# A change to a kernel

A Trainium2 kernel in raw Bass. Each change is traced through the code before it is run; then its result is given, and at the end why.

## The inputs

The reference program's inputs, by name, type and shape:

~~~text
L0_attn_x: float32 [16, 512, 128]
L0_attn_k1: float32 [16, 128]
L0_attn_k2: float32 [16, 128]
L0_attn_k3: float32 [16, 128]
L0_attn_a1: float32 [16, 64, 1]
L0_attn_a2: float32 [16, 64, 1]
L0_attn_b1: float32 [16, 64, 1]
L0_attn_b2: float32 [16, 64, 1]
L0_attn_c: float32 [16, 64, 1]
L0_attn_value_weight: float32 [16, 128, 64]
L0_attn_output_weight: float32 [16, 128, 64]
L0_ffn_Wr: float32 [128, 8]
L0_ffn_br: float32 [8]
L0_ffn_W1: float32 [8, 128, 256]
L0_ffn_b1: float32 [8, 256]
L0_ffn_W2: float32 [8, 256, 128]
L0_ffn_b2: float32 [8, 128]
L1_attn_Wqkv: float32 [384, 128]
L1_attn_Wout: float32 [128, 128]
L1_attn_Wpos: float32 [16, 4]
L1_attn_coeffs: float32 [4, 101]
L1_ffn_gate_w: float32 [8, 128]
L1_ffn_shared_gate: float32 [256, 128]
L1_ffn_shared_up: float32 [256, 128]
L1_ffn_shared_down: float32 [128, 256]
L1_ffn_r_gate: float32 [8, 256, 128]
L1_ffn_r_up: float32 [8, 256, 128]
L1_ffn_r_down: float32 [8, 128, 256]
~~~

## The kernel

This version passes the check below. Parts that the changes do not touch are left out, as marked.

~~~python
from collections import deque
from contextlib import ExitStack
import concourse.bass as bass
from concourse import mybir
F32 = mybir.dt.float32
BF16 = mybir.dt.bfloat16
U32 = mybir.dt.uint32
I32 = mybir.dt.int32
ALU = mybir.AluOpType
ACT = mybir.ActivationFunctionType
AX = mybir.AxisListType.X
P = 128
NB, N, W = 16, 512, 128
T = N // P
H, A = 16, 64
HA = H * A
SP_ = 64
E = 8
FH = 256
TAPS, RES, NF = 101, 64, 4
HD = W // H
DELTA = 2 * T - 1
UPAD = 2 * P
# ... lines 24 to 28 left out
BLOCK = 2 * P
BLOCKS = NB * N // BLOCK + E - 1
WB = FH + FH // P + FH // P * W + W
WD = 2 * FH + FH // P * W
# ... lines 33 to 38 left out
class Step:
    def __init__(self, b, half, par, mod=2):
        self.b, self.half, self.par, self.mod = b, half, par, mod
    def back(self, n=1):
        s = self
        for _ in range(n):
            s = Step(s.b - 1, s.half if s.par else s.half - 1, (s.par - 1) % s.mod, s.mod)
        return s
    def ahead(self):
        last = self.par == self.mod - 1
        return Step(self.b + 1, self.half + 1 if last else self.half, (self.par + 1) % self.mod, self.mod)
def at(b, mod=2):
    return Step(b, b // mod, b % mod, mod)
def steps(i, first, mod=2):
    return [Step(i * mod + (first + j), i + first // mod, j, mod) for j in range(mod)]
def need(eng, sem, n):
    if not (isinstance(n, int) and n <= 0):
        eng.wait_ge(sem, n)
# ... lines 57 to 59 left out
    def __init__(self, eng, sem, passed=None):
        self.eng, self.sem, self.passed = eng, sem, passed
        self.start, self.n, self.i, self.per = 0, 0, None, 0
    def did(self, ins):
        ins.then_inc(self.sem, 1)
        self.n += 1
    def wait(self, alone=False):
# ... lines 67 to 80 left out
    own.wait(alone=True)
# ... lines 82 to 85 left out
def norm_apply(v, src, dst, mv, rstd_ready, rstd, n, done):
    v.wait_ge(rstd_ready, n)
    for t in range(T):
        ins = v.tensor_scalar(dst[:, t, :], src[:, t, :], mv[:, t, 0:1], rstd[:, t:t + 1], ALU.subtract, ALU.mult)
# ... lines 90 to 97 left out
    own.wait(alone=True)
# ... lines 99 to 122 left out
def attention_one(nc, g, keep):
    io, sem = g.io, g.sem
    with ExitStack() as ctx:
        def sb(name, shape, dt=F32):
            return ctx.enter_context(nc.sbuf_tensor(name, shape, dt))
        bank = [ctx.enter_context(nc.psum_tensor(f"a_bank{i}", [P, 512], F32)) for i in range(6)]
        base_ps = ctx.enter_context(nc.psum_tensor("a_base", [P, HA], F32))
        v_ps, t_ps, misc, y_ps = bank[0:2], bank[2:4], bank[4], bank[5]
# ... lines 131 to 134 left out
        before_ps = misc[:, 0:T * E].rearrange("p (t e) -> p t e", t=T)
        total_ps = misc[:, T * E:2 * T * E].rearrange("p (t e) -> p t e", t=T)
        sel_ps = misc[:, 2 * T * E:3 * T * E].rearrange("p (t e) -> p t e", t=T)
        wk = sb("wk", [P, 3 * H])
        wv = sb("wv", [P, HA])
# ... lines 140 to 142 left out
        xT = [sb(f"xT{i}", [P, T, P]) for i in range(2)]
# ... lines 144 to 174 left out
        first_run = runs[:, 0, :]
# ... lines 176 to 191 left out
        line = sb("line", [H, DELTA * UPAD])
# ... lines 193 to 201 left out
        with nc.Block(no_gpsimd_drain=True) as block:
# ... lines 203 to 268 left out
            def _(pe):
# ... lines 270 to 340 left out
                    pe.wait_ge(sem("lg_read"), upto(s.b + 4))
                    need(pe, sem("count_read"), s.b)
# ... lines 343 to 352 left out
                def route_count(s):
                    pe.wait_ge(sem("oh_ready"), s.b + 1)
                    pe.wait_ge(sem("rsh_ready"), s.b + 1)
                    pe.wait_ge(sem("cbase_read"), upto(s.b + 4))
                    pe.wait_ge(sem("lg_read"), upto(s.b + 5))
                    nc.tensor.matmul(before_ps, keep.tri[:], oh[:], start=True, stop=True)
                    nc.tensor.matmul(total_ps, keep.ones[:], oh[:], start=True, stop=True).then_inc(sem("count_ready"), 1)
# ... lines 360 to 413 left out
            def _(act):
                def phase(k):
                    which, blk = k // SB, k % SB
                    need(act, sem("sine_ready"), k - 3)
                    nc.scalar.activation(ph[k % 4][:], pos[:], ACT.Identity, bias=turns[:, 2 + which, blk:blk + 1],
                                         scale=turns[:, which, blk:blk + 1]).then_inc(sem("phase_ready"), 1)
# ... lines 420 to 435 left out
                def front_own(s, t, half):
# ... lines 437 to 441 left out
                    for k in range(H // 2):
                        h = H // 2 * half + k
                        ins = nc.scalar.activation(dst[:, h * A:(h + 1) * A], v_ps[half][:, k * A:(k + 1) * A],
# ... lines 445 to 451 left out
                def back_apply(s):
# ... lines 453 to 455 left out
                    for t in range(T):
                        ins = nc.scalar.activation(x1[s.par][:, t, :], xr[:, t, :], ACT.Identity, bias=shift[:, t:t + 1],
                                                   scale=rstd[:, t:t + 1])
# ... lines 459 to 503 left out
            def _(pool):
# ... lines 505 to 522 left out
                    pool.wait_ge(sem("lg_read"), s.b + 1)
# ... lines 524 to 544 left out
                def route_one(s):
# ... lines 546 to 549 left out
                    need(pool, sem("count_read"), s.b)
                    apart(pool, sem("pool_passed"))
                    for t in range(T):
                        ins = nc.gpsimd.tensor_scalar(oh[:, t, :], keep.iota[:], idxf[:, t:t + 1], None, ALU.is_equal)
                    ins.then_inc(sem("oh_ready"), 1)
                def route_scatter(s, t):
                    if t == 0:
                        pool.wait_ge(sem("slot_ready"), s.b + 1)
                        pool.wait_ge(sem("rows_clear"), 16 * (s.b + 1))
                        apart(pool, sem("pool_passed"))
                    pool.indirect_dma_start(
                        out=io["xs_d"], out_offset=bass.IndirectOffsetOnAxis(ap=slot[s.par][:, t:t + 1], axis=0),
                        in_=x1[s.par][:, t, :], in_offset=None).then_inc(sem(f"scat{s.par}"), 16)
# ... lines 563 to 593 left out
            def _(dve):
# ... lines 595 to 600 left out
                def line_piece(k):
# ... lines 602 to 604 left out
                    elif k == 1:
                        dve.wait_ge(sem("table_ps"), 2)
                        v.tensor_copy(levels[:], misc[0:RES, 0:H]).then_inc(sem("table_sb"), 1)
                    else:
                        c = k - 2
                        dve.wait_ge(sem("line_ps"), c + 1)
                        v.tensor_copy(line[:, c * C4:(c + 1) * C4], t_ps[c % 2][0:H, 0:C4]).then_inc(sem("line_ready"), 1)
# ... lines 612 to 626 left out
                def front_clip(s):
                    dve.wait_ge(sem("lg_ready"), s.b + 1)
                    need(dve, sem("ez_ready"), s.b)
                    v.tensor_scalar(z[:], lg_ps, -LIMIT, LIMIT, ALU.max, ALU.min).then_inc(sem("lg_read"), 1)
# ... lines 631 to 668 left out
                def back_norm(s):
                    dve.wait_ge(sem("y_ready"), 4 * s.b + 4)
                    dve.wait_ge(sem(f"xtok_in{s.par}"), 16 * s.half + 16)
# ... lines 672 to 684 left out
                def route_choose(s):
# ... lines 686 to 691 left out
                    for t in range(T):
                        ins = v.max_index(idx[:, t, :], top[:, t, :], rl_ps[:, t, :])
                    ins.then_inc(sem("idx_ready"), 1)
                    need(dve, sem("rex_ready"), s.b)
                    v.tensor_tensor(rsh[:], rl_ps, top[:, :, 0:1].to_broadcast([P, T, E]), ALU.subtract).then_inc(sem("rsh_ready"), 1)
                def route_slots(s):
# ... lines 698 to 707 left out
                    v.tensor_tensor(sel[:], sel_ps, oh[:], ALU.mult).then_inc(sem("count_read"), 1)
                def route_put(s):
                    own.did(v.reciprocal(keep.prob[:, bass.ds(T * s.b, T)], rsum[:]))
                    dve.wait_ge(sem("count_read"), s.b + 1)
                    own.did(v.tensor_reduce(keep.slots[:, bass.ds(T * s.b, T)], sel[:], AX, ALU.add))
                    own.wait()
                    need(dve, sem(f"scat{s.par}"), 16 * T * s.half)
                    apart(dve, sem("dve_passed"))
                    v.tensor_copy(slot[s.par][:], keep.slots[:, bass.ds(T * s.b, T)]).then_inc(sem("slot_ready"), 1)
# ... lines 717 to 763 left out
class Plan:
    def __init__(self, nc, ctx, tag, keep):
        def sb(name, shape):
            return ctx.enter_context(nc.sbuf_tensor(f"{tag}_plan_{name}", shape, F32))
        self.nc, self.keep = nc, keep
# ... lines 769 to 772 left out
        v, keep = self.nc.vector, self.keep
# ... lines 774 to 810 left out
def experts(nc, g, keep, tag, src, dst, wall, gated):
    io = g.io
    HIDDEN = (2 if gated else 1) * FH
    CHUNKS = FH // P
# ... lines 815 to 817 left out
    def sem(name):
        return g.sem(f"{tag}_{name}")
    with ExitStack() as ctx:
        def sb(name, shape, dt=F32):
            return ctx.enter_context(nc.sbuf_tensor(f"{tag}_{name}", shape, dt))
        bank = [ctx.enter_context(nc.psum_tensor(f"{tag}_bank{i}", [P, CHUNKS * BLOCK], F32)) for i in range(8)]
# ... lines 824 to 833 left out
        xT = [sb(f"xT{i}", [P, BLOCK]) for i in range(2)]
# ... lines 835 to 840 left out
        def which(eng, table, n, top):
            return eng.value_load(table[0:1, bass.ds(n, 1)], min_val=0, max_val=top)
        def rows_of(name, first):
            return io[name][bass.ds(first, BLOCK), :].rearrange("(p t) w -> p t w", t=TB)
        with nc.Block(no_gpsimd_drain=True) as block:
            @block.sync
            def _(sp):
                def step(s, on):
                    if on[0]:
                        r = which(sp, keep.row, s.b, SPARE)
                        need(sp, sem("turn_ps"), s.b - 3)
# ... lines 852 to 863 stand in the diff
            def _(pool):
                own = Own(pool, sem("pool_own"), sem("pool_passed"))
                g.clear_past()
# ... lines 867 to 869 left out
                def line_split(a):
# ... lines 871 to 874 left out
                    rest = whole[:] if a == 0 else lparts[:, 2]
# ... lines 876 to 879 left out
                def line_spread(n):
# ... lines 881 to 885 left out
                    flat = keep.line[:].rearrange("r h d n -> r (h d n)")
                    src = bass.AP(io["lparts_d"].tensor, a % LINE_PARTS * LINE + first, [[1, ARRAY], [1, past - first]])
                    pool.dma_start(flat[ARRAY * a:ARRAY * (a + 1), first:past], src).then_inc(sem("line_in"), 16)
# ... lines 889 to 914 left out
                own = Own(dve, sem("own"), sem("dve_passed"))
# ... lines 916 to 952 left out
            def _(act):
                def step(s, on):
                    if on[0]:
                        act.wait_ge(sem("turn_ps"), s.b + 1)
                        need(act, sem("hidden_ps"), s.b - 1)
                        nc.scalar.copy(xT[s.par % 2][:], turn_ps[s.par % 2][:, 0:BLOCK]).then_inc(sem("xT_ready"), 1)
                    if on[1]:
# ... lines 960 to 964 left out
                        else:
                            need(act, sem("y_ps"), b.b - 1)
                            for c in range(CHUNKS):
                                ins = nc.scalar.activation(h[b.par % 2][:, c].rearrange("p t n -> p (t n)"),
                                                           h_ps[b.par % 2][:, c * BLOCK:(c + 1) * BLOCK], ACT.Relu,
                                                           bias=w[b.par][:, HIDDEN + c:HIDDEN + c + 1])
                            ins.then_inc(sem("h_ready"), 1)
                loop(step)
            @block.tensor
            def _(pe):
                def step(s, on):
                    if on[0]:
                        pe.wait_ge(sem(f"x_in{s.par}"), 16 * s.half + 16)
# ... lines 978 to 1003 left out
def attention_two(nc, g, keep):
    io = g.io
    G = 4
    GROUPS = H // G
# ... lines 1008 to 1025 left out
    BANKS = 3
    def sem(name):
        return g.sem(f"c_{name}")
    with ExitStack() as ctx:
        def sb(name, shape, dt=F32):
            return ctx.enter_context(nc.sbuf_tensor(f"c_{name}", shape, dt))
        s_ps = [ctx.enter_context(nc.psum_tensor(f"c_s{i}", [P, N], F32)) for i in range(BANKS)]
        u_ps = [ctx.enter_context(nc.psum_tensor(f"c_u{i}", [P, N], F32)) for i in range(BANKS)]
        o_ps = ctx.enter_context(nc.psum_tensor("c_o", [P, N], F32))
# ... lines 1035 to 1042 stand in the diff
        x1 = sb("x1", [P, T, W])
        yb = sb("yb", [P, T, W])
        rows = sb("rows", [P, T], U32)
# ... lines 1046 to 1056 left out
        xT = sb("xT", [P, T, P])
        qk = sb("qk", [P, 2, N])
# ... lines 1059 to 1068 left out
        line = keep.line
# ... lines 1070 to 1073 left out
        x3 = sb("x3", [P, T, W])
        xs = sb("xs", [P, T, W])
# ... lines 1076 to 1081 left out
        counts = sb("counts", [P, 2, T, E])
# ... lines 1083 to 1085 left out
        first_run = sb("first_run", [P, E])
        sig = sb("sig", [P, T])
        score = sb("score", [P, T])
        def split(s, eng, engine, ops):
            for w in range(2):
                eng.wait_ge(sem("qk_taken"), 2 * s.b + w + 1)
                need(eng, sem(f"parts_out{w}"), 16 * s.b)
                for a in range(PARTS - 1):
                    apart(eng, sem("split_passed"))
                    ops.did(engine.tensor_copy(parts[w][:, a], qk[:, w]))
                    ops.wait()
                    dst = qk[:, w] if a == 0 else parts[w][:, 2]
                    ins = engine.tensor_tensor(dst, qk[:, w], parts[w][:, a], ALU.subtract)
                    if a == 0:
                        ops.did(ins)
                        ops.wait()
                    else:
                        ins.then_inc(sem("parts_ready"), 1)
        def stack_rows(eng, s, j, half, st, w, walks):
            part = P * N
            for a in range(PARTS):
                rows = HD * (PARTS if a < PARTS - 1 else PARTS - 1)
                src = bass.AP(io["parts_d"].tensor,
                              (2 * s.par + w) * PARTS * part + (0 if walks else a * part) + (half * PAIRS + j * GP) * N,
                              [[part if walks else 0, rows // HD], [H * N, HD], [1, GP * N]])
                at_row = HALF * half + a * PARTS * HD
# ... lines 1112 to 1117 left out
            return 1 if n == ALL - 1 else n % BANKS
        def freed(s, n):
            last = {0: -4, 1: -1, 2: -2, ALL - 1: ALL - 3}
# ... lines 1121 to 1126 stand in the diff
            def __init__(self, tail, nxt, front):
                self.tail, self.nxt, self.front = tail, nxt, front
        def bodies(body):
# ... lines 1130 to 1132 left out
        with nc.Block(no_gpsimd_drain=True) as block:
            @block.sync
            def _(sp):
# ... lines 1136 to 1147 left out
                def stack(s, j, halves=(0, 1)):
                    if 0 in halves:
# ... lines 1150 to 1152 left out
                        need(sp, sem("u_ps"), ALL * (s.b - 1) + TILES * (j + 1))
# ... lines 1154 to 1164 left out
                def tops_get(s, j):
                    sp.wait_ge(sem("m_out"), 16 * group_of(s, j) + 16)
                    apart(sp, sem("sp_passed"))
                    need(sp, sem("u_ps"), ALL * (s.b - 1) + TILES * (j + 1))
# ... lines 1169 to 1208 left out
                for d, name in ((wq, "wq"), (wk, "wkk"), (wv, "wvv"), (wout, "wout"), (gw, "gw")):
                    sp.dma_start(d[:], io[name]).then_inc(sem("w_in"), 16)
# ... lines 1211 to 1225 left out
                sp.wait_ge(sem("u_ps"), ALL * NB)
                sp.dma_start(keep.wd, io["wd"].rearrange("e p f -> p e f")).then_inc(sem("experts_in"), 16)
# ... lines 1228 to 1233 left out
            def _(pool):
                g.clear_past()
                def gather(s):
# ... lines 1237 to 1239 left out
                    nc.gpsimd.tensor_copy(rows[:], keep.rows[:, bass.ds(T * s.b, T)]).then_inc(sem("rows_ready"), 1)
# ... lines 1241 to 1250 left out
                def tail_power(s):
                    pool.wait_ge(sem("var_ready"), s.b + 1)
                    ops.did(nc.gpsimd.tensor_tensor(rstd[:], ve[:], keep.minus_half[:], ALU.pow))
                    ops.wait()
                    nc.gpsimd.tensor_tensor(shift[:], mv[:, :, 0], rstd[:], ALU.mult).then_inc(sem("rstd_ready"), 1)
                def front_sum(s):
# ... lines 1257 to 1260 left out
                    ops.wait()
                    nc.gpsimd.tensor_tensor(yb[:], yb[:], x1[:], ALU.add).then_inc(sem("front_ready"), 1)
                def front_power(s):
                    pool.wait_ge(sem("front_var_ready"), s.b + 1)
                    ops.did(nc.gpsimd.tensor_tensor(front_rstd[:], front_ve[:], keep.minus_half[:], ALU.pow))
                    ops.wait()
                    nc.gpsimd.tensor_tensor(front_shift[:], front_mv[:, :, 0], front_rstd[:], ALU.mult
                                            ).then_inc(sem("front_rstd_ready"), 1)
                def route_rows(s):
                    pool.wait_ge(sem("score_ready"), s.b + 1)
                    need(pool, sem("scat"), 16 * T * s.b)
                    for t in range(T):
                        ins = nc.gpsimd.tensor_scalar(xs[:, t, :], x3[:, t, :], score[:, t:t + 1], None, ALU.mult)
                    ins.then_inc(sem("xs_ready"), 1)
                def route_slots(s):
                    pool.wait_ge(sem("count_read"), s.b + 1)
                    for t in range(T):
                        src = keep.run[:] if t == 0 else runs[:, t, :]
                        if t == 0:
                            ops.did(nc.gpsimd.tensor_copy(runs[:, 0, :], src))
# ... lines 1281 to 1287 stand in the diff
                    ops.wait()
                    ops.did(nc.gpsimd.tensor_tensor(sel[:, :, 0:4], sel[:, :, 0:4], sel[:, :, 4:8], ALU.add))
                    ops.wait()
                    ops.did(nc.gpsimd.tensor_tensor(sel[:, :, 0:2], sel[:, :, 0:2], sel[:, :, 2:4], ALU.add))
                    ops.wait()
                    ops.did(nc.gpsimd.tensor_tensor(slotf[:], sel[:, :, 0], sel[:, :, 1], ALU.add))
                    ops.wait()
                    nc.gpsimd.tensor_copy(keep.slots[:, bass.ds(T * s.b, T)], slotf[:]).then_inc(sem("slot_ready"), 1)
                    nc.gpsimd.tensor_copy(slot[:], slotf[:]).then_inc(sem("slot_ready"), 1)
                def scatter(s):
                    pool.wait_ge(sem("slot_ready"), 2 * s.b + 2)
                    pool.wait_ge(sem("xs_ready"), s.b + 1)
                    pool.wait_ge(sem("rows_clear"), 16 * (s.b + 1))
                    apart(pool, sem("pool_passed"))
                    for t in range(T):
# ... lines 1303 to 1305 left out
                        pool.indirect_dma_start(
                            out=io["zs_d"], out_offset=bass.IndirectOffsetOnAxis(ap=slot[:, t:t + 1], axis=0),
                            in_=xs[:, t, :], in_offset=None).then_inc(sem("scat"), 16)
# ... lines 1309 to 1311 left out
                def body(s, on):
# ... lines 1313 to 1324 left out
                    if on.front:
                        split(s.ahead().ahead(), pool, nc.gpsimd, ops)
                ops = Own(pool, sem("pool_own"))
# ... lines 1328 to 1332 left out
                selector()
                front_power(at(1))
                split(at(1), pool, nc.gpsimd, ops)
# ... lines 1336 to 1342 stand in the diff
            @block.tensor
            def _(pe):
                def scores(s, n):
# ... lines 1346 to 1358 left out
                def biased(s, n):
# ... lines 1360 to 1367 left out
                    mm.then_inc(sem("u_ps"), 1)
# ... lines 1369 to 1381 left out
                def tops_turn(s, j):
                    pe.wait_ge(sem("top_ready"), ALL * s.b + TILES * (j + 1))
                    nc.tensor.transpose(mT_ps, top_s[j % 2][:], keep.ident[:]).then_inc(sem("m_ps"), 1)
                def out_turn(s, j):
                    pe.wait_ge(sem("o_taken"), group_of(s, j) + 1)
                    for t in range(T):
                        mm = nc.tensor.transpose(tiles[:, t, :], oT[:, t * P:(t + 1) * P], keep.ident[:])
                    mm.then_inc(sem("on_ps"), 1)
                def front_turn(s):
                    pe.wait_ge(sem("x2_ready"), s.b + 1)
                    for t in range(T):
                        mm = nc.tensor.transpose(tiles[:, t, :], x2[s.b % 3][:, t, :], keep.ident[:])
# ... lines 1394 to 1406 stand in the diff
                    for t in range(T):
                        mm = nc.tensor.transpose(tiles[:, t, :], att[:, t].rearrange("p h d -> p (h d)"), keep.ident[:])
                    mm.then_inc(sem("attT_ps"), 1)
                def tail_out(s):
                    pe.wait_ge(sem("attT_ready"), s.b + 1)
                    for t in range(T):
                        mm = nc.tensor.matmul(tiles[:, t, :], xT[:, t, :], wout[:], start=True, stop=True)
# ... lines 1414 to 1424 left out
                def route_count(s):
                    pe.wait_ge(sem("oh_ready"), s.b + 1)
                    nc.tensor.matmul(before_ps, keep.tri[:], oh[:], start=True, stop=True)
                    nc.tensor.matmul(total_ps, keep.ones[:], oh[:], start=True, stop=True).then_inc(sem("count_ready"), 1)
                def others(s, p, on):
                    b = s.b
                    if p == 1:
                        pe.wait_ge(sem("qk_taken"), 2 * b + 4 if on.nxt else 2 * NB)
                        if on.tail:
                            pe.wait_ge(sem("on_read"), GROUPS * b - 1)
# ... lines 1435 to 1438 left out
                    if on.tail and p == 4:
                        pe.wait_ge(sem("m_ready"), group_of(s, 2))
                        pe.wait_ge(sem("v_taken"), b + 2 if on.nxt else NB)
# ... lines 1442 to 1455 left out
                    if p == 16:
                        pe.wait_ge(sem("on_read"), GROUPS * b + 1)
                        tops_turn(s, 3)
# ... lines 1459 to 1461 left out
                    if on.tail and p == 20:
                        pe.wait_ge(sem("on_read"), GROUPS * b + 2)
# ... lines 1464 to 1481 stand in the diff
                        pe.wait_ge(sem("on_read"), GROUPS * b + 3)
                        front_turn(s.ahead().ahead())
                    if on.front and p in (30, 31):
                        front_qk(s.ahead().ahead(), p - 30)
                def body(s, on):
                    for p in range(SLOTS):
# ... lines 1488 to 1491 left out
                        elif on.nxt:
                            scores(s.ahead(), u - ALL)
                            scores(s.ahead(), u - ALL + 1)
# ... lines 1495 to 1500 left out
                        elif on.tail:
                            values(s.back(), SETS - 1, p)
                        others(s, p, on)
                pe.wait_ge(sem("w_in"), 80)
# ... lines 1505 to 1511 stand in the diff
                    scores(at(0), n)
                    if n == 4:
# ... lines 1514 to 1516 left out
                    if n == TILES + 2:
                        pe.wait_ge(sem("qk_taken"), 4)
                        tops_turn(at(0), 0)
# ... lines 1520 to 1524 left out
                pe.wait_ge(sem("on_read"), GROUPS * NB - 1)
# ... lines 1526 to 1533 left out
            def _(act):
                def exps(s, n):
                    act.wait_ge(sem("u_ps"), ALL * s.b + n + 1)
                    if n % G == 0:
                        need(act, sem("pv_done"), SETS * s.b + n // G - 1)
                    nc.scalar.activation(pT[n // G % 2][:, n % G, :], u_ps[bank_of(n)][:], ACT.Exp).then_inc(sem("exp_done"), 1)
# ... lines 1540 to 1547 left out
                def front_turn(s):
                    act.wait_ge(sem("x2T_ps"), s.b + 1)
                    need(act, sem("v_ps"), s.b)
                    need(act, sem("rl_ps"), s.b - 2)
                    nc.scalar.copy(xT[:], tiles).then_inc(sem("x2T_ready"), 1)
# ... lines 1553 to 1566 stand in the diff
                    act.wait_ge(sem("v_ps"), min(s.b + 2, NB) if isinstance(s.b, int) else s.b + 2)
                    nc.scalar.copy(xT[:], tiles).then_inc(sem("attT_ready"), 1)
                def scaled(src, dst, rstd, shift, some):
                    for t in some:
                        ins = nc.scalar.activation(dst[:, t, :], src[:, t, :], ACT.Identity, bias=shift[:, t:t + 1],
                                                   scale=rstd[:, t:t + 1])
                    return ins
# ... lines 1574 to 1581 left out
                def tail_last(s):
                    scaled(x3, x3, rstd, shift, (2, 3)).then_inc(sem("x3_ready"), 1)
                def route_turn(s):
                    act.wait_ge(sem("x3T_ps"), s.b + 1)
                    nc.scalar.copy(xT[:], tiles).then_inc(sem("x3T_ready"), 1)
                def route_exp(s):
                    act.wait_ge(sem("oh_ready"), s.b + 1)
                    need(act, sem("xs_ready"), s.b)
                    nc.scalar.activation(sig[:], top[:, :, 0], ACT.Exp, scale=-1.0).then_inc(sem("sig_ready"), 1)
# ... lines 1591 to 1646 left out
                out_copy(s, GROUPS - 1)
                tail_turn(s)
                tail_first(s)
# ... lines 1650 to 1655 stand in the diff
                own = Own(dve, sem("own"), sem("dve_passed"))
                v.memset(blank[:], 0.0).then_inc(sem("blank_ready"), 1)
                own.did(v.tensor_scalar(keep.run[:], keep.iota[:], float(REGION), None, ALU.mult))
                own.wait()
                def front_sum(s):
# ... lines 1661 to 1663 left out
                    own.did(v.tensor_tensor(yb[:], yb[:], keep.prob[:, bass.ds(T * s.b, T)].unsqueeze(2)
# ... lines 1665 to 1706 left out
                def out_norm(s, j):
                    own.wait()
                    v.tensor_tensor(att[:, :, G * j:G * j + G, :], heads[:, :, :, 0:HD],
                                    rden[:].unsqueeze(3).to_broadcast([P, T, G, HD]), ALU.mult).then_inc(sem("on_read"), 1)
                def tail_sum(s):
                    need(dve, sem("x3_out"), 16 * s.b)
                    need(dve, sem("xs_ready"), s.b)
                    dve.wait_ge(sem("y_ps"), s.b + 1)
                    v.tensor_tensor(x3[:], tiles, x2[s.b % 3][:], ALU.add).then_inc(sem("y_read"), 1)
# ... lines 1716 to 1722 left out
                def route_tops(s):
                    dve.wait_ge(sem("rl_ps"), s.b + 1)
                    v.tensor_copy(lg[:], rl_ps).then_inc(sem("lg_read"), 1)
                    dve.wait_ge(sem("lg_read"), s.b + 1)
# ... lines 1727 to 1740 left out
                def route_score(s):
                    dve.wait_ge(sem("sig_ready"), s.b + 1)
                    own.did(v.tensor_scalar(score[:], sig[:], 1.0, None, ALU.add))
                    own.wait()
                    need(dve, sem("xs_ready"), s.b)
                    v.reciprocal(score[:], score[:]).then_inc(sem("score_ready"), 1)
# ... lines 1747 to 1753 stand in the diff
                        route_tops(s.back())
                    if p == 29:
                        out_den(s, 2)
# ... lines 1757 to 1837 left out
                out_den(s, GROUPS - 1)
                out_norm(s, GROUPS - 1)
                tail_sum(s)
                tail_stats(s, range(T))
                tail_gathered(s)
                tail_spread(s)
                route_tops(s)
# ... lines 1845 to 1853 stand in the diff
    CHUNKS = FH // P
    def sem(name):
        return g.sem(f"e_{name}")
    with ExitStack() as ctx:
        def sb(name, shape, dt=F32):
            return ctx.enter_context(nc.sbuf_tensor(f"e_{name}", shape, dt))
# ... lines 1860 to 1868 stand in the diff
        h = [sb(f"h{i}", [P, CHUNKS, T, P]) for i in range(2)]
        part = sb("part", [P, T, W])
        xr = [sb(f"xr{i}", [P, T, W]) for i in range(2)]
# ... lines 1872 to 1874 left out
        rstd = [sb(f"rstd{i}", [P, T]) for i in range(2)]
        shift = [sb(f"shift{i}", [P, T]) for i in range(2)]
        y = [sb(f"y{i}", [P, T, W]) for i in range(4)]
# ... lines 1878 to 1895 stand in the diff
                for k in range(4):
                    sp.wait_ge(sem(f"out{k}"), 16 * NB // 4)
            @block.gpsimd
            def _(pool):
                g.clear_past()
                def gather(s, t):
                    if t == 0:
                        need(pool, sem("y_read"), s.b - 3)
                        need(pool, sem(f"routed_in{s.par}"), 16 * T * s.half)
# ... lines 1905 to 1924 left out
            def _(pe):
                def hidden(s, c):
                    if c == 0:
                        pe.wait_ge(sem("xT_ready"), s.b + 1)
                    need(pe, sem("h_ready"), CHUNKS * s.b + c - 1)
                    for k, ps in enumerate((gate_ps, up_ps)):
# ... lines 1931 to 1937 stand in the diff
                    mm.then_inc(sem("turn_ps"), 1)
                def out(s):
                    pe.wait_ge(sem("h_ready"), CHUNKS * s.b + CHUNKS)
                    need(pe, sem("y_read"), s.b - 1)
                    for t in range(T):
                        for c in range(CHUNKS):
# ... lines 1944 to 1950 stand in the diff
                        hidden(at(k, 4), 1)
                    if k >= 1:
# ... lines 1953 to 1956 left out
            def _(act):
                def turned(s):
                    act.wait_ge(sem("turn_ps"), s.b + 1)
                    need(act, sem("hidden_ps"), CHUNKS * (s.b - 1))
                    nc.scalar.copy(xT[s.par % 2][:], turn_ps[s.par % 2][:]).then_inc(sem("xT_ready"), 1)
                def gated(s, c):
                    act.wait_ge(sem("hidden_ps"), CHUNKS * s.b + c + 1)
                    need(act, sem("h_ready"), CHUNKS * s.b + c - 1)
                    nc.scalar.activation(gate[c][:], gate_ps[c][:], ACT.Silu).then_inc(sem("gate_ready"), 1)
                def apply(s):
                    act.wait_ge(sem("rstd_ready"), s.b + 1)
                    need(act, sem(f"out{s.par}"), 16 * s.half)
                    for t in range(T):
                        ins = nc.scalar.activation(y[s.par][:, t, :], xr[s.par % 2][:, t, :], ACT.Identity,
                                                   bias=shift[s.par % 2][:, t:t + 1], scale=rstd[s.par % 2][:, t:t + 1])
                    ins.then_inc(sem("out_ready"), 1)
                turned(at(0, 4))
                for k in range(NB + 3):
# ... lines 1975 to 1978 left out
                    if k < NB:
                        gated(at(k, 4), 1)
# ... lines 1981 to 1983 left out
            def _(dve):
                v = nc.vector
                own = Own(dve, sem("own"), sem("dve_passed"))
                def product(s, c):
                    if c == 0:
                        need(dve, sem("y_ps"), s.b - 1)
                    dve.wait_ge(sem("gate_ready"), CHUNKS * s.b + c + 1)
# ... lines 1991 to 1999 stand in the diff
                    own.wait()
                    dve.wait_ge(sem("y_ps"), s.b + 1)
                    v.tensor_tensor(xr[p][:], y_ps[p], part[:], ALU.add).then_inc(sem("y_read"), 1)
# ... lines 2003 to 2021 left out
def program(nc, io, stages=5):
    g, keep = Bag(), Bag()
    g.io = io
    with ExitStack() as ctx:
        sems = {}
        spare = deque(nc.free_semaphores[8:])
        def sem(name):
            if name not in sems:
                sems[name] = nc.alloc_semaphore(name=name, num=spare.popleft())
            return sems[name]
# ... lines 2032 to 2040 left out
        def sb(name, shape, dt=F32):
            return ctx.enter_context(nc.sbuf_tensor(name, shape, dt))
        g.sem, g.clear_past = sem, clear_past
        keep.ident = sb("ident", [P, P])
        keep.tri = sb("tri", [P, P])
        keep.ones = sb("ones", [P, P])
        keep.minus_half = sb("minus_half", [P, T])
        keep.iota = sb("iota", [P, E])
        keep.run = sb("run", [P, E])
        keep.turn = sb("turn", [P, BLOCKS])
        keep.offs = sb("offs", [P, E])
        keep.row = sb("row", [P, BLOCKS], I32)
        keep.expert = sb("expert", [P, BLOCKS], I32)
        keep.prob = sb("prob", [P, NB * T])
        keep.slots = sb("slots", [P, NB * T])
        keep.rows = sb("rows", [P, NB * T], U32)
        keep.bias = sb("bias", [P, H, DELTA, P])
        keep.early = sb("early", [P, E * WB])
# ... lines 2059 to 2065 stand in the diff
            stage(attention_two)
        if stages >= 4:
            stage(experts, "d", "zs_d", "us_d", keep.wd, True)
# ... lines 2069 to 2072 left out
_SCRATCH = {"line_d": ([H, DELTA * UPAD], F32), "bias_d": ([H, P, DELTA, P], F32), "x1_d": ([NB, P, T, W], F32), "xs_d": ([ROWS, W], F32),
            "ys_d": ([BLOCKS * BLOCK, W], F32), "x3_d": ([NB, P, T, W], F32), "zs_d": ([ROWS, W], F32),
# ... lines 2075 to 2125 left out
    io = {}
    for name, a in arrays.items():
        io[name] = nc.dram_tensor(f"in_{name}", a.shape, mybir.dt.from_np(a.dtype), kind="ExternalInput").ap()
    for name, (shape, dt) in _SCRATCH.items():
        io[name] = nc.dram_tensor(name, shape, dt, kind="Internal").ap()
# ... lines 2131 to 2141 left out
~~~

## The check

Each version is built for the chip and then run in the instruction-level simulator with its race detector on. The run must end, and the outputs must be finite and agree with the reference within bounds. A version can fail by a data race, a semaphore race, a deadlock, NaN or inf, wrong values, a read of memory that it has not written, or a refusal by the build. The simulator fills memory that was never written with NaN and refuses most reads of bytes that still belong to an earlier tile.

## Change 1, to the kernel above

~~~diff
--- before.py
+++ after.py
@@ -852,12 +852,20 @@
                         sp.dma_start(x[s.par][:], rows_of(src, r)).then_inc(sem(f"x_in{s.par}"), 16)
                     if on[4] and (s.b % 2 == 1 or s.b - 4 == BLOCKS - 1):
                         store((s.b - 4) // 2)
+                    if gated and s.b == 6:
+                        sp.dma_start(keep.sgu, io["sgu"]).then_inc(sem("next_in"), 16)
+                        sp.dma_start(keep.sd, io["sd"]).then_inc(sem("next_in"), 16)
+                    if gated and 8 <= s.b < 12:
+                        sp.dma_start(keep.x3[s.b - 8], io["x3_d"][bass.ds(s.b - 8, 1)].rearrange("o p t w -> p (o t) w")
+                                     ).then_inc(sem("next_in"), 16)
                 def store(q):
                     n = min(2, BLOCKS - 2 * q)
                     sp.wait_ge(sem("y_ready"), 2 * q + n)
                     pair = io[dst][2 * BLOCK * q:2 * BLOCK * q + BLOCK * n, :].rearrange("(k p t) w -> p k t w", k=n, t=TB)
                     sp.dma_start(pair, y[q % 2][:, 0:n]).then_inc(sem(f"y_out{q % 2}"), 16)
                 loop(step)
+                if gated:
+                    sp.wait_ge(sem("next_in"), 16 * 6)
                 for k in range(2):
                     sp.wait_ge(sem(f"y_out{k}"), 16 * (((BLOCKS + 1) // 2 + 1 - k) // 2))
             @block.gpsimd
@@ -1035,8 +1043,9 @@
         misc = ctx.enter_context(nc.psum_tensor("c_misc", [P, N], F32))
         tiles = misc[:].rearrange("p (t w) -> p t w", t=T)
         rl_ps = misc[:, 0:T * E].rearrange("p (t e) -> p t e", t=T)
-        before_ps = misc[:, 64:64 + T * E].rearrange("p (t e) -> p t e", t=T)
-        total_ps = misc[:, 64 + T * E:64 + 2 * T * E].rearrange("p (t e) -> p t e", t=T)
+        counts_ps = misc[:, P:P + 2 * T * E]
+        before_ps = counts_ps[:, 0:T * E].rearrange("p (t e) -> p t e", t=T)
+        total_ps = counts_ps[:, T * E:2 * T * E].rearrange("p (t e) -> p t e", t=T)
         mT_ps = misc[0:TILES, 0:P]
         wq, wk, wv, wout = (sb(n, [P, W]) for n in ("wq", "wkk", "wvv", "wout"))
         gw = sb("gw", [P, E])
@@ -1121,6 +1130,10 @@
             return ALL * s.b + last.get(n, n - BANKS) + 1
         def group_of(s, j):
             return GROUPS * s.b + j
+        def qk_ps(s, w):
+            return u_ps[0][:] if s.b == 0 and w == 1 else misc[:]
+        def v_ps(s):
+            return u_ps[1][:].rearrange("p (t w) -> p t w", t=T) if s.b == 0 else tiles
         def rows_of(h):
             return slice(HALF * (h % 2), HALF * (h % 2) + HALF)
         class Flags:
@@ -1281,7 +1294,10 @@
                         nxt = runs[:, t + 1, :] if t < T - 1 else first_run[:]
                         ops.did(nc.gpsimd.tensor_tensor(nxt, counts[:, 1, t, :], src, ALU.add))
                         ops.wait()
-                    ops.did(nc.gpsimd.tensor_copy(keep.run[:], first_run[:]))
+                    if isinstance(s.b, int) and s.b == NB - 1:
+                        nc.gpsimd.tensor_copy(keep.run[:], first_run[:]).then_inc(sem("run_ready"), 1)
+                    else:
+                        ops.did(nc.gpsimd.tensor_copy(keep.run[:], first_run[:]))
                     ops.did(nc.gpsimd.tensor_tensor(sel[:], counts[:, 0], runs[:], ALU.add))
                     ops.wait()
                     ops.did(nc.gpsimd.tensor_tensor(sel[:], sel[:], oh[:], ALU.mult))
@@ -1336,7 +1352,6 @@
                 bodies(body)
                 scatter(at(NB - 2))
                 tail_power(at(NB - 1))
-                route_rows(at(NB - 1))
                 route_slots(at(NB - 1))
                 scatter(at(NB - 1))
                 pool.wait_ge(sem("scat"), 16 * T * NB)
@@ -1394,13 +1409,13 @@
                     mm.then_inc(sem("x2T_ps"), 1)
                 def front_qk(s, w):
                     pe.wait_ge(sem("x2T_ready"), s.b + 1)
-                    if w == 1:
+                    if w == 1 and s.b > 0:
                         pe.wait_ge(sem("qk_taken"), 2 * s.b + 1)
-                    nc.tensor.matmul(misc[:], (wq, wk)[w][:], xT[:].rearrange("p t n -> p (t n)"), start=True, stop=True
+                    nc.tensor.matmul(qk_ps(s, w), (wq, wk)[w][:], xT[:].rearrange("p t n -> p (t n)"), start=True, stop=True
                                      ).then_inc(sem("qk_ps"), 1)
                 def front_v(s):
                     for t in range(T):
-                        mm = nc.tensor.matmul(tiles[:, t, :], xT[:, t, :], wv[:], start=True, stop=True)
+                        mm = nc.tensor.matmul(v_ps(s)[:, t, :], xT[:, t, :], wv[:], start=True, stop=True)
                     mm.then_inc(sem("v_ps"), 1)
                 def tail_turn(s):
                     pe.wait_ge(sem("on_read"), GROUPS * s.b + GROUPS)
@@ -1464,18 +1479,17 @@
                         route_turn(s.back())
                     if on.tail and p == 21:
                         route_logits(s.back())
-                    if on.tail and p == 25:
-                        pe.wait_ge(sem("lg_read"), b)
-                        route_count(s.back())
-                    if on.nxt and p == 26:
-                        pe.wait_ge(sem("on_read"), GROUPS * b + 2)
+                    if p == 26:
                         if on.tail:
-                            pe.wait_ge(sem("count_read"), b)
-                        tops_turn(s.ahead(), 0)
+                            pe.wait_ge(sem("lg_read"), b)
+                            route_count(s.back())
+                        if on.nxt:
+                            pe.wait_ge(sem("on_read"), GROUPS * b + 2)
+                            tops_turn(s.ahead(), 0)
                     if p == 28:
                         if on.nxt:
                             pe.wait_ge(sem("m_ready"), group_of(s, 5))
-                        else:
+                        if on.tail:
                             pe.wait_ge(sem("count_read"), b)
                         out_turn(s, 2)
                     if on.front and p == 29:
@@ -1505,7 +1519,6 @@
                 front_turn(at(0))
                 front_qk(at(0), 0)
                 front_qk(at(0), 1)
-                pe.wait_ge(sem("qk_taken"), 2)
                 front_v(at(0))
                 pe.wait_ge(sem("v_taken"), 1)
                 for n in range(2 * LEAD):
@@ -1553,14 +1566,14 @@
                 def front_qk(s, w):
                     act.wait_ge(sem("qk_ps"), 2 * s.b + w + 1)
                     need(act, sem("parts_ready"), 2 * s.b + w - 1)
-                    nc.scalar.activation(qk[:, w], misc[:], ACT.Copy, scale=HD ** -0.5 if w == 0 else 1.0
+                    nc.scalar.activation(qk[:, w], qk_ps(s, w), ACT.Copy, scale=HD ** -0.5 if w == 0 else 1.0
                                          ).then_inc(sem("qk_taken"), 1)
                 def front_v(s):
                     act.wait_ge(sem("v_ps"), s.b + 1)
                     need(act, sem("pv_done"), SETS * (s.b - 1))
                     for t in range(T):
                         ins = nc.scalar.copy(vst[s.par][:, t, 0:H * VC].rearrange("p (h d) -> p h d", d=VC)[:, :, 0:HD],
-                                             tiles[:, t, :].rearrange("p (h d) -> p h d", h=H))
+                                             v_ps(s)[:, t, :].rearrange("p (h d) -> p h d", h=H))
                     ins.then_inc(sem("v_taken"), 1)
                 def tail_turn(s):
                     act.wait_ge(sem("attT_ps"), s.b + 1)
@@ -1650,6 +1663,11 @@
                 tail_last(s)
                 route_turn(s)
                 route_exp(s)
+                act.wait_ge(sem("score_ready"), NB)
+                act.wait_ge(sem("scat"), 16 * T * (NB - 1))
+                for t in range(T):
+                    ins = nc.scalar.activation(xs[:, t, :], x3[:, t, :], ACT.Copy, scale=score[:, t:t + 1])
+                ins.then_inc(sem("xs_ready"), 1)
             @block.vector
             def _(dve):
                 v = nc.vector
@@ -1747,7 +1765,7 @@
                 def route_take(s):
                     dve.wait_ge(sem("count_ready"), s.b + 1)
                     need(dve, sem("slot_ready"), 2 * s.b)
-                    v.tensor_copy(counts[:].rearrange("p k t e -> p (k t e)"), misc[:, 64:64 + 2 * T * E]
+                    v.tensor_copy(counts[:].rearrange("p k t e -> p (k t e)"), counts_ps
                                   ).then_inc(sem("count_read"), 1)
                 def early(s, p, on):
                     if on.tail and p == 22:
@@ -1845,9 +1863,9 @@
                 route_index(s, range(T))
                 route_float(s)
                 route_onehot(s)
+                route_score(s)
                 route_take(s)
-                route_score(s)
-                dve.wait_ge(sem("slot_ready"), 2 * NB)
+                dve.wait_ge(sem("run_ready"), 1)
                 plan.work_out(own, sem("plan_ready"))
 def finish(nc, g, keep):
     io = g.io
@@ -1860,9 +1878,7 @@
         bank = [ctx.enter_context(nc.psum_tensor(f"e_bank{i}", [P, N], F32)) for i in range(8)]
         turn_ps, gate_ps, up_ps = bank[0:2], bank[2:4], bank[4:6]
         y_ps = [b[:].rearrange("p (t w) -> p t w", t=T) for b in bank[6:8]]
-        sgu = sb("sgu", [P, 2, FH])
-        sd = sb("sd", [P, CHUNKS, W])
-        x3 = [sb(f"x3{i}", [P, T, W]) for i in range(4)]
+        sgu, sd, x3 = keep.sgu, keep.sd, keep.x3
         routed = [sb(f"routed{i}", [P, T, W]) for i in range(4)]
         xT = [sb(f"xT{i}", [P, N]) for i in range(2)]
         gate = [sb(f"gate{i}", [P, N]) for i in range(2)]
@@ -1878,18 +1894,16 @@
         with nc.Block(no_gpsimd_drain=True) as block:
             @block.sync
             def _(sp):
-                sp.dma_start(sgu[:], io["sgu"]).then_inc(sem("w_in"), 16)
-                sp.dma_start(sd[:], io["sd"]).then_inc(sem("w_in"), 16)
                 def load(s):
                     need(sp, sem("y_read"), s.b - 3)
-                    sp.dma_start(x3[s.par][:], io["x3_d"][bass.ds(s.b, 1)].rearrange("o p t w -> p (o t) w")
+                    sp.dma_start(x3[s.par], io["x3_d"][bass.ds(s.b, 1)].rearrange("o p t w -> p (o t) w")
                                  ).then_inc(sem(f"x3_in{s.par}"), 16)
                 def store(s):
                     sp.wait_ge(sem("out_ready"), s.b + 1)
                     sp.dma_start(io["out"][bass.ds(s.b, 1)].rearrange("o p t w -> p (o t) w"), y[s.par][:]
                                  ).then_inc(sem(f"out{s.par}"), 16)
                 for k in range(NB + 6):
-                    if k < NB:
+                    if 4 <= k < NB:
                         load(at(k, 4))
                     if k >= 6:
                         store(at(k - 6, 4))
@@ -1931,7 +1945,7 @@
                         mm = nc.tensor.matmul(ps[c][:], sgu[:, k, c * P:(c + 1) * P], xT[s.par % 2][:], start=True, stop=True)
                     mm.then_inc(sem("hidden_ps"), 1)
                 def turn(s):
-                    pe.wait_ge(sem(f"x3_in{s.par}"), 16 * s.half + 16)
+                    need(pe, sem(f"x3_in{s.par}"), 16 * s.half)
                     need(pe, sem("xT_ready"), s.b - 1)
                     for t in range(T):
                         mm = nc.tensor.transpose(turn_ps[s.par % 2][:, t * P:(t + 1) * P], x3[s.par][:, t, :], keep.ident[:])
@@ -1944,7 +1958,6 @@
                             mm = nc.tensor.matmul(y_ps[s.par % 2][:, t, :], h[s.par % 2][:, c, t, :], sd[:, c, :],
                                                   start=(c == 0), stop=(c == CHUNKS - 1))
                     mm.then_inc(sem("y_ps"), 1)
-                pe.wait_ge(sem("w_in"), 32)
                 for k in range(-2, NB + 1):
                     if 0 <= k < NB:
                         hidden(at(k, 4), 0)
@@ -1991,9 +2004,9 @@
                     v.tensor_tensor(h[s.par % 2][:, c].rearrange("p t n -> p (t n)"), up_ps[c][:], gate[c][:], ALU.mult
                                     ).then_inc(sem("h_ready"), 1)
                 def beside(s):
-                    dve.wait_ge(sem(f"x3_in{s.par}"), 16 * s.half + 16)
+                    need(dve, sem(f"x3_in{s.par}"), 16 * s.half)
                     dve.wait_ge(sem(f"routed_in{s.par}"), 16 * T * s.half + 16 * T)
-                    own.did(v.tensor_tensor(part[:], x3[s.par][:], routed[s.par][:], ALU.add))
+                    own.did(v.tensor_tensor(part[:], x3[s.par], routed[s.par][:], ALU.add))
                 def total(s):
                     p = s.par % 2
                     need(dve, sem("out_ready"), s.b - 1)
@@ -2059,7 +2072,13 @@
         keep.wb = keep.early[:].rearrange("p (e f) -> p e f", e=E)
         stage(attention_one)
         keep.line = sb("spread_line", [P, H, DELTA, UPAD], BF16)
-        keep.wd = keep.line[:].rearrange("r h d n -> r (h d n)").bitcast(F32)[:, 0:E * WD].rearrange("p (e f) -> p e f", e=E)
+        flat = keep.line[:].rearrange("r h d n -> r (h d n)").bitcast(F32)
+        keep.wd = flat[:, 0:E * WD].rearrange("p (e f) -> p e f", e=E)
+        rest = flat[:, E * WD:]
+        keep.sgu = rest[:, 0:2 * FH].rearrange("p (k f) -> p k f", k=2)
+        keep.sd = rest[:, 2 * FH:2 * FH + FH // P * W].rearrange("p (c w) -> p c w", w=W)
+        x3 = rest[:, 2 * FH + FH // P * W:2 * FH + FH // P * W + 4 * T * W]
+        keep.x3 = [x3[:, T * W * i:T * W * (i + 1)].rearrange("p (t w) -> p t w", t=T) for i in range(4)]
         if stages >= 2:
             stage(experts, "b", "xs_d", "ys_d", keep.wb, False)
         if stages >= 3:
~~~

### Trace

1. The diff, in order.
 - experts, SP: when `gated`, loads `keep.sgu` and `keep.sd` at b=6 and `keep.x3[0..3]` at b=8..11, counted on `next_in`, with a wait for 96.
 - attention_two: `counts_ps` moves from misc columns 64:128 to 128:192.
 - `qk_ps` and `v_ps`: block 0 uses u_ps[0] and u_ps[1].
 - Pool `route_slots`: the last block signals `run_ready`. `route_rows(NB-1)` leaves Pool, and ACT writes the last xs instead.
 - PE: `route_count` moves from p=25 to p=26. The `count_read` wait moves from before `tops_turn(ahead, 0)` to p=28. `qk_taken` waits for block 0 go.
 - DVE tail: `route_score` goes before `route_take`, and `run_ready` replaces `slot_ready`.
 - finish: sgu, sd and x3 come from keep. Loads start at block 4, and the `x3_in` counts drop by 16.
 - program: keep views are cut from `keep.line`.

2. Space of the new views. `keep.line` has 16·7·256 = 28672 bf16 elements, or 14336 fp32 per partition. `keep.wd` takes 8·(512+256) = 6144, leaving 8192. sgu takes 512, sd 256 and x3 4·4·128 = 2048, 2816 in all. The views fit and do not overlap wd. The fp32 view starts are aligned.

3. Who writes them before finish reads? There are two weight DMAs and four x3 DMAs, six in all, and 16·6 = 96 matches the wait. BLOCKS = 32+7 = 39, so b=6 and b=8..11 all occur. The source `x3_d` is written in the earlier attention_two stage. The last use of the bias line is by PE in that stage; wd itself is loaded over it after `u_ps` reaches ALL*NB. SP's wait for 96 stands in the d block, before finish, so PE and DVE in finish find landed bytes.

4. finish counts. `load` runs for b=4..15. For b=4, par 0 and half 1, the need is 16, given by load(4). For b=15, half 3, the need is 48, the third load on par 3. For b=0..3 the need is 0. load(4) waits `y_read` ≥ 1, which follows beside(0) and therefore the reads of x3[0]; turn(0) precedes y(0). This closes.

5. Is `s.b > 0` legal if b is a runtime value? The neighbouring line indexes `x2[s.b % 3]`, apparently a list of tiles, and the gated stage uses `if ... s.b % 2 == 1`. Both call for Python integers, so the comparison is plain. The definition of x2 is left out.

6. Block 0 banks. front_qk(0,0) writes misc, front_qk(0,1) writes u_ps[0] and front_v writes u_ps[1], each a different bank from what ACT reads. The first scores follow `pe.wait_ge(sem("v_taken"), 1)`. ACT raises that after its v read, with `pv_done` at a negative need; its call order at the start is left out. Later writers of misc in the preamble wait `qk_taken` 4. No fault shows.

7. `run_ready`. Pool's copy into `keep.run` reads first_run after `ops.wait()`. DVE waits for 1. Later Pool instructions read counts, runs, oh and sel and do not write run. What plan reads is left out beyond its region counts. Slots are covered by scatter's `slot_ready` ≥ 32. Closed on the printed lines.

8. Last xs. ACT waits `score_ready` 16 and `scat` 16·4·15 = 960, so the old xs has been read. x3 was written by ACT itself, but route_turn waits `x3T_ps`, a PE transpose of x3. scatter(15) waits `xs_ready` 16. DVE's route_score need of 15 can be met only by Pool's fifteen, since ACT's increment needs score 16 first. There is no cycle: route_exp needs `oh_ready`, which DVE raised earlier, and route_take needs `count_ready` and `slot_ready` 30, which Pool's earlier blocks raise. Closed.

9. Now p=26 with tail and nxt both on, for example b=5. PE issues `route_count(s.back())`, which writes misc[:,128:192] and raises `count_ready`. It then waits `on_read` ≥ 22 and, in tops_turn, `top_ready` ≥ ALL·6+TILES, and transposes into `mT_ps = misc[0:TILES, 0:P]`. Columns 0:128 and 128:192 do not overlap. The bank is the same, though: misc is [P, 512] fp32, one 2 KiB bank, and both accesses touch partitions 0 to 31.

10. What does DVE do then? route_take waits `count_ready` and copies `counts_ps` out of misc, raising `count_read`. The old code had `pe.wait_ge(sem("count_read"), b)` before this transpose. The new one waits only at p=28. The Trainium skill's PSUM page says that a TensorE write and a VectorE read in one bank and quadrant collide even at disjoint columns.

11. Could `on_read` order them? The value 4b+2 belongs to the current block's second group of heads, and p=20 already waited for it before this route_count. It is met and orders nothing.

12. Could `top_ready` order them, by DVE running route_take before top tile 15 of the next block? In `body` the scores precede `others(s, p, on)`. The preamble pairs `n == TILES + 2` with the same tops_turn, and `freed` gives n−BANKS+1: for n = TILES+2 that is TILES tiles released. If p=26 has the same lead, the top for tile TILES−1 is already required before route_count is issued. DVE's route_take cannot start before `count_ready`, so it comes after that top. The sem used with `freed` and DVE's slot for route_take are left out, but the printed counts point to no ordering.

13. Is the collision window real? `tops_turn` directly follows the matmul that raises `count_ready`, with its waits likely already satisfied. DVE begins its 64-column read on that same increment. Both accesses can run together, for each block with a tail and a next.

14. The neighbour p=28: `count_read` ≥ b is now taken for every tail, and out_turn writes all of misc after it. For b=0 there is no tail and no count to protect. For b=15 the wait is as before. Closed, but too late for step 9.

15. Weighing: keep views, finish counts, run_ready and the ACT xs all close. The remaining fault is the PE transpose into bank misc with no wait on DVE's read of the counts in that bank. Values would stay right by address, so a bank conflict report is the expected first failure. Doubt remains from the unseen DVE order.

Verdict before the run: it fails with a data race (chance of passing: 32 in 100).

### Result

The version failed with a data race.

~~~text
PsumBankConflict: PSUM bank conflict (core 0): DVE READ(c_misc) and the earlier PE WRITE(c_misc) both use PSUM bank 7, partitions 0-31, and nothing orders them: the earlier instruction is PE instruction #2887 and engine DVE is only synchronized with PE instructions through #2886.
Prior Instruction I-15350 :  PE Matmult wait:S[c_top_ready]>=144 out=[dt.float32@c_misc_set:[[512, 16], [1, 128]]] in=[dt.float32@ident_set:[[128, 128], [1, 128]], dt.float32@c_tops0_set:[[16, 128], [1, 16]]] start_tensor_calc=True stop_tensor_calc=True is_transpose=True tile_size=(128, 32) tile_position=(0, 0)  update:S[c_m_ps]++1
Current Instruction I-29895 : DVE TensorCopy wait:S[c_count_ready]>=1 out=[dt.float32@c_counts_set:[[64, 128], [1, 64]]] in=[dt.float32@c_misc_set+128:[[512, 128], [1, 64]]]  update:S[c_count_read]++1
~~~

## Trying a fix

Steps 9 to 13 found this: PE #2887 is the `tops_turn` transpose into `mT_ps`, and DVE's copy on `count_ready` >= 1 reads `c_misc+128`, both in bank 7, partitions 0-31. Restoring the `count_read` wait at p=26 orders the pair; p=28 comes too late.

~~~diff
--- before.py
+++ after.py
@@ -1486,4 +1486,6 @@
                         if on.nxt:
                             pe.wait_ge(sem("on_read"), GROUPS * b + 2)
+                            if on.tail:
+                                pe.wait_ge(sem("count_read"), b)
                             tops_turn(s.ahead(), 0)
                     if p == 28:
~~~

For `s.back()` the copy raises `count_read` to b, so the transpose follows the read. The original waited for the same count before the same transpose, and `count_ready` is raised before the new wait, so a cycle is unlikely. DVE's slot for `route_take` is left out. A second fault in the later stages, the keep views or the last block's ACT scaling, could still show, but the trace closed those. Chance of passing: 83 in 100.

The patched version failed with a data race.

~~~text
RaceCondition: Single-core race (core 0)
WRITE(c_slot) without proper synchronization with prior op READ(c_slot) that updates c_scat to 912, but this WRITE only waited on c_scat >= 896.
Prior Instruction I-13874 :  PL DMACopy out=[dt.float32@zs_d_set:[[128, 70144], [1, 128]]] in=[dt.float32@c_xs_set:[[512, 128], [1, 128]], dt.uint32@c_slot_set:[[4, 128], [1, 1]], R[Pool_last_index_13872]] queue=qPoolDynamic mode=Copy oob_is_err=True cce_op=AluOpType.bypass single_packet=False ant_dge_precooked=False  update:S[c_scat]+=16
Current Instruction I-13910 :  PL TensorCopy out=[dt.uint32@c_slot_set:[[4, 128], [1, 4]]] in=[dt.float32@c_slotf_set:[[4, 128], [1, 4]]]  update:S[c_slot_ready]++1
~~~

### A second try, on top of the first

The PSUM conflict is no longer reported; this race is another fault. The prior DMACopy, taking `c_scat` from 896 to 912, reads `c_slot`. With T = 4 a block's scatters add 64, so 896 is fourteen blocks and this is the first scatter of block 14. The current TensorCopy is `route_slots(at(NB - 1))` rewriting `slot`, with only 896 waited for. Elsewhere `need(pool, sem("scat"), 16 * T * s.b)` in `route_rows` likely covers this too. Change 1 deleted `route_rows(at(NB - 1))`; ACT's 960 wait protects `xs`, but Pool never waits for ACT before rewriting `slot`. Step 8 checked only `xs`. The repair must supply 960 on Pool before that write. The wait goes where the call stood, leaving the scaling on ACT. The deleted `score_ready` wait needs no replacement: `scatter` waits for `xs_ready`.

~~~diff
--- before.py
+++ after.py
@@ -1353,4 +1353,5 @@
                 scatter(at(NB - 2))
                 tail_power(at(NB - 1))
+                pool.wait_ge(sem("scat"), 16 * T * (NB - 1))
                 route_slots(at(NB - 1))
                 scatter(at(NB - 1))
~~~

All fifteen earlier blocks' scatters are issued before this wait, so 960 is reached without the last block, and the last block's scatters come after it in Pool's order. That covers all four reads of `slot` by block 14, and no cycle arises. The remaining risk is a fault further on, in `run_ready`, the ACT-written `xs`, the plan or `finish`, which no run has reported on yet. Chance of passing: 84 in 100.

The patched version passed the check.

The pass confirms both waits together; the `scat` wait had no run without the `count_read` wait, and the patched version was not run on a chip. That every earlier block's scatters are issued before the new wait rests on left-out lines of Pool's `body`; the run, which ended, bears it out. Both faults are cured. Given up are the transpose's overlap with DVE's counts read, and an early start of block 15's `route_slots`, where only the `slot` copy needs 960. "Pool never waits for ACT" is too broad: `count_read` follows ACT's `sig_ready`, through DVE's `route_score`, but not ACT's `scat` wait.

## Why change 1 failed

The deciding rule comes from the message and the Trainium skill's PSUM page: two engines must be kept apart by bank and quadrant, whatever the columns. Before the change, the `count_read` wait ahead of the transpose did that.

The second rule is the one the second message applies: a scatter's read of its index tile counts as ended only with its DMA's completion increment, so a rewrite of `slot` must be ordered after the full `scat` count, even on the issuing engine. The deleted `route_rows` call supplied it.

A chip would be harmed when the two PSUM accesses overlap: the skill page reports a `PSUM_COLLISION` error and wrong data for colliding readers, disjoint columns included.

The trace in hindsight. The forecast was right. Steps 9 and 10 decided the first failure. Step 12 rested on left-out lines and on a guessed lead for p == 26; the message settles that doubt, since it finds nothing that orders the two accesses.

Step 6 is false in "Later writers of misc in the preamble wait `qk_taken` 4": that count needs block 1's two `front_qk` copies, whose matmuls write misc before it is reached. Its finding of no fault does not need the claim, because the printed `v_taken` >= 1 wait stands before the later preamble work, provided that ACT, whose call order there is left out, makes block 0's two `front_qk` copies before its v copy.

Step 15 is false in "the ACT xs all close" and "The remaining fault". The "Closed." of step 8 falls with it: that step checked `xs`, `x3` and `score`, not only `xs` as the second try says, but it left out `slot`, and the run after the first try reported the race there. In the patched version Pool waits for 960 before block 15's `route_slots`.

To carry over. When a change moves a PSUM region to separate columns and then delays or drops a wait, check bank and 32-partition quadrant, because two engines' accesses to separate columns of one bank and quadrant still collide when they overlap in time. When a call moves to another engine, list every buffer that its waits protected, index tiles included.
